# A change to a kernel

A Trainium2 kernel in Tile for eight cores. Each change is traced through the code before it is run; then its result is given, and at the end why.

## The inputs

From the reference program:

~~~python
kernel_name = 'mk_conv_preact_d1_conv_nchw384_9683d1'
_drawn_inputs = setup_float32
def setup_float32(seed: int = 0):
    np.random.seed(seed)
    _w = jnp.asarray
    def _rec_inputs():
        import jax
        import jax.numpy as jnp
        _gk = jax.random.key(0)
        x = -0.0002221 + 1 * jax.random.normal(jax.random.fold_in(_gk, 1), (16, 384, 64, 64), jnp.float32)
        return x
    x = _rec_inputs()
    def _L0_conv_setup():
        import jax, jax.numpy as jnp
        import numpy as np
        DIM = 384
        HEAD_DIM = 32
        NUM_HEADS = DIM // HEAD_DIM
        DOWN = 2
        EPS = 1e-12
        def conv1x1(x, w, b):
            y = jnp.einsum('oc,bchw->bohw', w, x)
            if b is not None:
                y = y + b[None, :, None, None]
            return y
        key = jax.random.key(0)
        ks = jax.random.split(key, 7)
        s = 1.0 / np.sqrt(DIM)
        x = jax.random.normal(ks[0], (16, DIM, 64, 64), dtype=jnp.float32)
        qk_w = jax.random.normal(ks[1], (2 * DIM, DIM), dtype=jnp.float32) * s
        qk_b = jax.random.normal(ks[2], (2 * DIM,), dtype=jnp.float32) * 0.02
        v_w = jax.random.normal(ks[3], (DIM, DIM), dtype=jnp.float32) * s
        v_b = jax.random.normal(ks[4], (DIM,), dtype=jnp.float32) * 0.02
        proj_w = jax.random.normal(ks[5], (DIM, DIM), dtype=jnp.float32) * s
        proj_b = jax.random.normal(ks[6], (DIM,), dtype=jnp.float32) * 0.02
        temperature = jnp.ones((NUM_HEADS, 1, 1), dtype=jnp.float32)
        return {'x': x, 'qk_w': qk_w, 'qk_b': qk_b, 'v_w': v_w, 'v_b': v_b, 'proj_w': proj_w, 'proj_b': proj_b, 'temperature': temperature}
    _L0_conv_all = _L0_conv_setup()
    _L0_conv_in = {k: v for k, v in _L0_conv_all.items() if k in ('qk_w', 'qk_b', 'v_w', 'v_b', 'proj_w', 'proj_b', 'temperature', )}
    del _L0_conv_all
    return {
        "x": x,
        "L0_conv_qk_w": _L0_conv_in["qk_w"],
        "L0_conv_qk_b": _L0_conv_in["qk_b"],
        "L0_conv_v_w": _L0_conv_in["v_w"],
        "L0_conv_v_b": _L0_conv_in["v_b"],
        "L0_conv_proj_w": _L0_conv_in["proj_w"],
        "L0_conv_proj_b": _L0_conv_in["proj_b"],
        "L0_conv_temperature": _L0_conv_in["temperature"],
    }
def setup_float32(seed=0):
    import zlib
    import numpy as np
    out = dict(_drawn_inputs(seed))
    spreads = {'L0_conv_temperature': (1.0, 0.6)}
    factors = {'L0_conv_qk_w': 36.521, 'L0_conv_qk_b': 64.0, 'L0_conv_v_b': 22.959}
    for name, (base, spread) in spreads.items():
        noise = np.random.default_rng([zlib.crc32(name.encode()), seed]).standard_normal(out[name].shape)
        drawn = base * np.exp(spread * noise) if base else spread * noise
        out[name] = jnp.asarray(drawn.astype(out[name].dtype))
    for name, factor in factors.items():
        out[name] = (out[name] * factor).astype(out[name].dtype)
    return out
def setup_inputs():
    return {k: jnp.asarray(v).astype(jnp.bfloat16) for k, v in setup_float32(0).items()}
~~~

## The kernel

This version passes the check below. Parts that the changes do not touch are left out, as marked.

~~~python
from concourse import bass, mybir
from concourse.libnrt import ArmIdentity, PhysicalAddress
from concourse.replica_groups import get_dma_mask_from_physical
BF = mybir.dt.bfloat16
F32 = mybir.dt.float32
ALU = mybir.AluOpType
AF = mybir.ActivationFunctionType
AX = mybir.AxisListType
ET = mybir.EngineType
C = 384
KC = 3
UPX = 1024
NU = 4
NB = 2
NPIX = 4096
NDS = 1024
NS = 8
FLOOR = (1e-12 / 32.0) ** 2
def input_shard_spec():
    return {"x": (("core_a", "core_b", "hbm"), None, None, None)}
def _arm_table():
    table = {}
    for k in range(512):
        arm = ArmIdentity(k, n=512)
        table[(arm.node_id_4, arm.logical)] = arm.pa
    return table
def kernel(tc, ins, outs):
# ... lines 28 to 32 left out
    p_w, p_b = ins["L0_conv_proj_w"], ins["L0_conv_proj_b"]
    temp = ins["L0_conv_temperature"]
    phys = _arm_table()
    xv = x.rearrange("b (k p) h w -> b p k (h w)", p=128)
    ov = out.rearrange("b (k p) h w -> b p k (h w)", p=128)
# ... lines 38 to 43 left out
    ):
        recv = [
            [rp.tile([128, 2, KC, 512], BF, name=f"recv_{s}_{j}") for j in range(2)]
            for s in range(1, 8)
        ]
        def ps(name, tag, shape=(128, 512), dt=F32):
            return psp.tile(list(shape), dt, name=name, tag=tag, bufs=1)
# ... lines 51 to 54 left out
        ) as cc:
# ... lines 56 to 58 left out
            first_tile = pp.tile([128, 2, KC, 256], BF, name="x_first")
            for b in range(NB):
# ... lines 61 to 63 left out
                for j, n in enumerate(cuts):
# ... lines 65 to 67 left out
                    else:
                        t = pp.tile([128, n // h, KC, h], BF, name=f"x_{b}_{j}")[:]
# ... lines 70 to 72 left out
            def halves(b):
                out_ = []
                for t, px, n in pieces[b]:
                    h = min(n, 512)
                    out_ += [(t[:, j], px + j * h, h) for j in range(n // h)]
                return out_
            wqk = pp.tile([128, 6, C], BF, name="wqk")
            wv = pp.tile([128, KC, C], BF, name="wv")
            pw = pp.tile([128, KC, C], BF, name="pw")
            bcol = pp.tile([128, 2 * KC], BF, name="bcol")
            vbc = pp.tile([128, KC], BF, name="vbc")
            pbc = pp.tile([128, KC], BF, name="pbc")
            tcol = pp.tile([128, KC], BF, name="tcol")
            def load_x(b):
                for ap, px, n in sorted(halves(b), key=lambda h: (h[2] == 256, h[1])):
                    nc.sync.dma_start(out=ap, in_=xv[b][:, :, px : px + n])
# ... lines 89 to 97 left out
            nc.sync.dma_start(out=pw[:], in_=p_w.rearrange("(t p) c -> p t c", p=128))
            nc.sync.dma_start(out=wv[:], in_=v_w.rearrange("(t p) c -> p t c", p=128))
            nc.sync.dma_start(out=vbc[:], in_=v_b.rearrange("(k p) -> p k", p=128))
            nc.sync.dma_start(out=pbc[:], in_=p_b.rearrange("(k p) -> p k", p=128))
            load_x(1)
            ident = pp.tile([128, 128], BF, name="ident")
            indt = pp.tile([128, KC, 32], F32, name="indt")
            indTt = pp.tile([128, C], BF, name="indTt")
            gst = [pp.tile([128, 2, 2], BF, name=f"gs{b}") for b in range(NB)]
            first_y = pp.tile([128, 2, KC, 256], BF, name="y_first")
            ones = pp.tile([128, 512], BF, name="ones")
            avg = pp.tile([128, 2, 128], BF, name="avg")
            eights = pp.tile([128, 1], BF, name="eights")
            xT = pp.tile([128, 2 * NU, 400], BF, name="xT")
            adiag = pp.tile([128, KC, 128], BF, name="adiag")
            wqkT = [pp.tile([128, KC, C], BF, name=f"ws{q}") for q in range(2)]
            T01 = [pp.tile([128, KC, NS], F32, name=f"T{b}") for b in range(NB)]
            T2s = [pp.tile([128, KC, 2, 2], F32, name=f"TT{b}") for b in range(NB)]
            tkd = pp.tile([128, KC, 128], BF, name="tkd")
            tqr = pp.tile([128, 128], BF, name="tqr")
            tcm = pp.tile([128, KC + 1, 2 * KC], BF, name="tcm")
            pTs = pp.tile([128, KC, C], BF, name="pTs")
            mask = pp.tile([128, 4, 32], F32, name="mask")
            indb = pp.tile([128, KC, 32], BF, name="indb")
            onesf = pp.tile([128, 1], F32, name="onesf")
# ... lines 123 to 127 left out
            for b in range(NB):
                nc.vector.memset(T01[b][:], 0.0)
                nc.vector.memset(T2s[b][:], 0.0)
                nc.vector.memset(gst[b][:], 0.0)
            nc.vector.memset(xT[:, :, C : C + 1], 1.0)
            nc.vector.memset(mask[:], 0.0)
            for g in range(4):
# ... lines 135 to 143 left out
            tcs = pp.tile([128, KC], F32, name="tcs")
            def make_indicators():
                nc.gpsimd.memset(indt[:], 1.0 / (12 * NPIX))
                nc.gpsimd.affine_select(
                    out=indt[:], in_=indt[:], compare_op=ALU.is_ge, fill=0.0,
                    base=0, pattern=[[128, KC], [-12, 32]], channel_multiplier=1,
                )
                nc.gpsimd.affine_select(
                    out=indt[:], in_=indt[:], compare_op=ALU.is_ge, fill=0.0,
                    base=11, pattern=[[-128, KC], [12, 32]], channel_multiplier=-1,
                )
                nc.gpsimd.tensor_scalar(indb[:], indt[:], 12.0 * NPIX, None, ALU.mult)
            pbf = pp.tile([128, KC], F32, name="pbf")
            def make_indicators_t():
                nc.gpsimd.memset(indTt[:], 1.0)
                nc.gpsimd.affine_select(
                    out=indTt[:], in_=indTt[:], compare_op=ALU.is_ge, fill=0.0,
                    base=0, pattern=[[1, C]], channel_multiplier=-12,
                )
                nc.gpsimd.affine_select(
                    out=indTt[:], in_=indTt[:], compare_op=ALU.is_ge, fill=0.0,
                    base=11, pattern=[[-1, C]], channel_multiplier=12,
                )
            def warm(n, tag, cols=512):
                t = ps("warm", tag)
                for _ in range(n):
                    nc.tensor.matmul(
                        t[:, 0:cols], lhsT=ones[:, 0:128], rhs=ones[:, 0:cols], start=True, stop=True
                    )
            def copy(eng, out_, in_):
                if eng is nc.scalar:
                    nc.scalar.copy(out_, in_)
                else:
                    eng.tensor_copy(out_, in_)
            def batch(b):
                first = b == 0
                sml = nc.gpsimd if first else nc.vector
                V = nc.vector
# ... lines 182 to 186 left out
                G = [ps(f"G{k}", f"A{k}") for k in range(KC)]
                rows = [
                    wp.tile([128, KC, 256], BF, name=f"rows{i}", tag="rows", bufs=3)
# ... lines 190 to 193 left out
                sqp = ps("sqp", "D1")
                proc = [*range(1, 2 * NU), 0] if first else [*range(2 * NU)]
                def square_tt(eng, i, ks, piece=None):
                    tag = "sq" if eng is nc.gpsimd else "sqv"
                    junk = wp.tile([128, len(ks), 512], BF, name=tag, tag=tag, bufs=3 if eng is nc.gpsimd else 2)
                    for j, (ap, off, n) in enumerate(spans[proc[i]]):
                        if piece not in (None, j):
                            continue
                        src, dst = ap[:, ks[0] : ks[-1] + 1, :], junk[:, :, off : off + n]
                        eng.tensor_tensor(dst, src, src, ALU.mult)
                        for d, k in enumerate(ks):
                            sqs.setdefault(i, []).extend(
                                (junk[:, d, off + m : off + m + 128], k) for m in range(0, n, 128)
                            )
                def square_act(i, k, piece=None):
                    junk = wp.tile([128, 512], BF, name="junka", tag="junka", bufs=1)
                    for j, (ap, off, n) in enumerate(spans[proc[i]]):
                        if piece in (None, j):
                            nc.scalar.activation(
                                junk[:, off : off + n], ap[:, k, :], AF.Square,
                                accum_out=T2[:, k, 0, 1:2] if piece == 0 else T[:, k, i + j : i + j + 1],
                            )
                def square_sum(i):
                    n = len(sqs[i])
                    for j, (sq, k) in enumerate(sqs[i]):
                        nc.tensor.matmul(
                            sqp[:, 0:32], lhsT=sq, rhs=indb[:, k, :],
                            start=(i == 0 and j == 0), stop=(i == last and j == n - 1), skip_group_check=True,
                        )
                def row_add(i, piece=None):
                    for j, (ap, off, n) in enumerate(spans[proc[i]]):
                        if piece not in (None, j):
                            continue
                        rv = ap.rearrange("p k (r a w) -> p k r a w", a=2, w=64)
                        dst = rows[i][:, :, off // 2 : (off + n) // 2].rearrange("p k (r w) -> p k r w", w=64)
                        V.tensor_tensor(dst, rv[:, :, :, 0], rv[:, :, :, 1], ALU.add)
                def fold(src, lo, n, dst, at):
                    h = n // 2
                    V.tensor_tensor(
                        dst[:, :, at : at + h], src[:, :, lo : lo + h], src[:, :, lo + h : lo + n], ALU.add
                    )
                def transp_shift(i):
                    tp = tps[i] = ps(f"tp{i}", ("B0", "B1", "D0")[i % 3])
                    nc.tensor.matmul(
                        tp[:, 0:C], lhsT=avg[:, 1], rhs=arow[:], start=True, stop=False, skip_group_check=True
                    )
                def transp(i):
                    if i < last:
                        tps[i] = ps(f"tp{i}", ("B0", "B1", "D0")[i % 3])
                    tp = tps[i]
                    for k in range(KC):
                        v = rows[i][:, k, :].rearrange("p (w e) -> p e w", e=2)
                        for j in range(2):
                            nc.tensor.matmul(
                                tp[:, k * 128 : (k + 1) * 128], lhsT=v[:, j], rhs=ident[:],
                                start=(j == 0 and i < last), stop=(j == 1), skip_group_check=i == last,
                            )
                def gram(i, cols=True, ks=range(KC)):
                    st, sp = i == 0, i >= 2 * NU - 2
                    skip = i == 2 * NU - 1
                    for k in ks:
                        nc.tensor.matmul(
                            G[k][:, k * 128 : C], lhsT=xT[:, i, k * 128 : (k + 1) * 128],
                            rhs=xT[:, i, k * 128 : C], start=st, stop=sp, skip_group_check=skip,
                        )
                        if cols:
                            col_sum(i, k)
                def col_sum(i, k):
                    nc.tensor.matmul(
                        sqp[:, 32 + k : 33 + k], lhsT=xT[:, i, k * 128 : (k + 1) * 128],
                        rhs=xT[:, i, C : C + 1],
                        start=(i == 0 and k == 0 and not first), stop=(i >= last - 1 and k == KC - 1),
                        skip_group_check=True,
                    )
                wT = [None] * KC
                def w_transpose(k, os=range(6)):
                    if wT[k] is None:
                        wT[k] = ps(f"wT{k}", ("B0", "B1", "D0")[k], (128, 2 * C), BF)
                    for o in os:
                        nc.tensor.transpose(
                            wT[k][:, o * 128 : (o + 1) * 128], wqk[:, o, k * 128 : (k + 1) * 128], ident[:]
                        )
                f64 = wp.tile([128, KC, 128], BF, name="f64", tag="f64", bufs=1)
                f32 = wp.tile([128, KC, 64], BF, name="f32", tag="f32", bufs=1)
                arow = wp.tile([128, C], BF, name="arow", tag="arow", bufs=1)
                a8 = wp.tile([128, KC], F32, name="a8", tag="a8", bufs=2)
                a7 = wp.tile([128, KC], F32, name="a7", tag="a7", bufs=2)
                def shifted(i):
                    V.tensor_tensor(xT[:, i, 0:C], tps[i][:, 0:C], arow[:], ALU.subtract)
                for i in range(last):
# ... lines 284 to 302 left out
                    elif i > 1:
# ... lines 304 to 317 left out
                        if i == 4:
                            V.tensor_copy(a8[:], ac[:, 0:KC])
                            sml.tensor_scalar(a7[:], a8[:], 0.875, None, ALU.mult)
                i, r7 = last, rows[last]
                if first:
                    row_add(i, 0)
# ... lines 324 to 331 left out
                    gram(i - 1, ks=(1, 2))
                    square_sum(i - 1)
                    square_tt(nc.gpsimd, i, [2], 1)
                    square_tt(V, i, [0], 1)
                    fold(r7, 0, 256, f64, 0)
# ... lines 337 to 354 left out
                if first:
                    make_indicators_t()
                    nc.gpsimd.tensor_scalar(tcs[:], tcol[:], float(2**30), None, ALU.mult)
                    nc.gpsimd.tensor_copy(pbf[:], pbc[:])
                    sqc = wp.tile([128, 32], F32, name="sqc", tag="sqc", bufs=1)
                    V.tensor_copy(sqc[:], sqp[:, 0:32])
                copy(nc.scalar if first else V, xT[:, last, 0:C], tps[last][:, 0:C])
                w_transpose(0, range(KC, 2 * KC))
                gram(last, False)
                wraw = wp.tile([128, C], BF, name="wraw", tag="wraw", bufs=1)
                nc.scalar.copy(wraw[:], wT[0][:, C : 2 * C])
                sc = wp.tile([128, KC], F32, name="sc", tag="sc", bufs=2)
                ssh = wp.tile([128, KC], F32, name="ssh", tag="ssh", bufs=2)
                sml.tensor_tensor(sc[:], T2[:, :, 0, 0], T2[:, :, 1, 0], ALU.add)
                sml.tensor_tensor(ssh[:], sc[:], a8[:], ALU.subtract)
                gp = ps("gp", "D0")
                for k in range(KC):
                    nc.tensor.matmul(
                        gp[0:32, 0:4], lhsT=indt[:, k, :], rhs=T2[:, k].rearrange("p j t -> p (j t)"),
                        start=(k == 0), stop=(k == KC - 1),
                    )
                if first:
                    nc.tensor.matmul(
                        gp[0:32, 1:2], lhsT=sqc[:], rhs=onesf[:], start=False, stop=True,
                        skip_group_check=True,
                    )
                Gc = wp.tile([128, KC, C], BF, name="Gc", tag="Gc", bufs=1)
                def g_evac(k, eng):
                    copy(eng, Gc[:, k, k * 128 : C], G[k][:, k * 128 : C])
                g_evac(0, nc.scalar)
                g_evac(1, nc.scalar)
                gs = wp.tile([32, 4], F32, name="gs", tag="gs", bufs=2)
                V.tensor_reduce(gs[:, 0:2], gp[0:32, 0:4].rearrange("p (j t) -> p t j", t=2), AX.X, ALU.add)
# ... lines 388 to 391 left out
                gh = gst[b][0:32]
                V.tensor_scalar(gs[:, 2:3], gs[:, 2:3], 0.0, 1e-5, ALU.min, ALU.subtract)
                V.tensor_copy(gh[:, 0, 0:1], gs[:, 0:1])
                nc.scalar.activation(gs[:, 3:4], gs[:, 2:3], AF.Ln, scale=-1.0)
                V.tensor_tensor(gh[:, 1, 0:1], gs[:, 0:1], gh[:, 0, 0:1], ALU.subtract)
                nc.scalar.activation(gh[:, 0, 1:2], gs[:, 3:4], AF.Exp, scale=-0.5)
                low = ps("low", "C0", (128, 2 * C), BF)
# ... lines 399 to 406 left out
                bp = ps("bp", "D1")
                for k in range(KC):
                    for j in range(2):
                        nc.tensor.matmul(
                            bp[:, 2 * k : 2 * k + 2], lhsT=indTt[:, k * 128 : (k + 1) * 128],
                            rhs=gst[b][:, j, :], start=(j == 0), stop=(j == 1),
                        )
                mr = wp.tile([128, KC, 2], F32, name="mr", tag="mr", bufs=2)
                V.tensor_copy(mr[:].rearrange("p k t -> p (k t)"), bp[:, 0:6])
                w_transpose(2, range(KC))
                nc.scalar.copy(Gc[:, 1, 0:128], low[:, 0:128])
                nc.scalar.copy(Gc[:, 2, 0:256], low[:, 128:384])
                ws = wqkT
                def w_scale(eng, part, k):
                    src = wraw[:] if (part, k) == (1, 0) else wT[k][:, part * C : (part + 1) * C]
                    if eng is nc.scalar:
                        nc.scalar.activation(ws[part][:, k, :], src, AF.Copy, scale=mr[:, k, 1:2])
                    else:
                        V.tensor_scalar(ws[part][:, k, :], src, mr[:, k, 1:2], None, ALU.mult)
                uf = wp.tile([128, KC], F32, name="uf", tag="uf", bufs=2)
                ub = wp.tile([128, KC, 2], BF, name="ub", tag="ub", bufs=2)
                sml.tensor_scalar(ub[:, :, 1], ssh[:], 1.0 / NPIX, None, ALU.mult)
                sml.tensor_scalar(uf[:], sc[:], 1.0 / NPIX, None, ALU.mult)
                nm = wp.tile([128, KC, 2], BF, name="nm", tag="nm", bufs=2)
                nf = wp.tile([128, KC], F32, name="nf", tag="nf", bufs=2)
                sml.tensor_scalar(nf[:], mr[:, :, 0], -1.0, None, ALU.mult)
                sml.tensor_copy(nm[:, :, 0], nf[:])
                sml.tensor_tensor(nm[:, :, 1], nf[:], nm[:, :, 0], ALU.subtract)
                H = [wp.tile([128, KC, C], BF, name=f"H{p}", tag=f"H{p}", bufs=1) for p in range(2)]
                E = [wp.tile([128, KC, C], BF, name=f"E{p}", tag=f"E{p}", bufs=1) for p in range(2)]
                hp = [None, None]
                def h_one(part, k, c):
                    nc.tensor.matmul(
                        hp[part][c][:, 0:C], lhsT=Gc[:, k, c * 128 : (c + 1) * 128],
                        rhs=ws[part][:, k, :], start=(k == 0), stop=(k == KC - 1),
                    )
                def h0_col(c):
                    for k in range(c + 1):
                        nc.tensor.matmul(
                            hp[0][c][:, 0:C], lhsT=Gh[:, c, :] if k == c else Gc[:, k, c * 128 : (c + 1) * 128],
                            rhs=ws[0][:, k, :], start=(k == 0), stop=(k == c),
                        )
                def h_evac(part, c, eng):
                    if eng is nc.scalar:
                        nc.scalar.activation(H[part][:, c, :], hp[part][c][:, 0:C], AF.Copy, scale=(2 - part) / 16384)
                    else:
                        V.tensor_scalar(H[part][:, c, :], hp[part][c][:, 0:C], 1.0 / 16384, None, ALU.mult)
                def e_mul(part, c):
                    V.tensor_tensor(E[part][:, c, :], H[part][:, c, :], ws[part][:, c, :], ALU.mult)
                w_scale(V, 1, 0)
                w_scale(nc.scalar, 1, 1)
                w_scale(nc.scalar, 1, 2)
                hp[1] = [ps(f"H1{c}", ("A0", "D1", "A1")[c]) for c in range(KC)]
                def h_row(part, k, cs=range(KC)):
                    for c in cs:
                        h_one(part, k, c)
                h_row(1, 0)
                Gh = wp.tile([128, KC, 128], BF, name="Gh", tag="Gh", bufs=1)
                for k in range(KC):
                    sml.tensor_scalar(Gh[:, k, :], Gc[:, k, k * 128 : (k + 1) * 128], 0.5, None, ALU.mult)
                V.tensor_tensor(ub[:, :, 0], uf[:], mr[:, :, 0], ALU.subtract)
                w_scale(V, 0, 0)
                w_scale(V, 0, 1)
                if first:
                    wvs = wp.tile([128, KC, C], BF, name="wvs", tag="wvs", bufs=1)
                    def v_scale(eng, c, src):
                        if eng is nc.scalar:
                            nc.scalar.activation(wvs[:, c, :], src, AF.Copy, scale=mr[:, c, 1:2])
                        else:
                            V.tensor_scalar(wvs[:, c, :], src, mr[:, c, 1:2], None, ALU.mult)
                h_row(1, 1)
                h_row(1, 2)
                if first:
                    for e in range(KC):
                        nc.tensor.transpose(
                            low[:, C + e * 128 : C + (e + 1) * 128], wv[:, e, 256:384], ident[:]
                        )
                w_scale(V, 0, 2)
                if first:
                    v_scale(nc.scalar, 2, low[:, C : 2 * C])
# ... lines 487 to 500 left out
                tsq = wp.tile([128, KC, 2], F32, name="tsq", tag="tsq", bufs=2)
                tk2 = wp.tile([128, KC], F32, name="tk2", tag="tk2", bufs=1)
                tqs = wp.tile([128, 2, KC], F32, name="tqs", tag="tqs", bufs=2)
                tq2 = wp.tile([128, KC], BF, name="tq2", tag="tq2", bufs=1)
# ... lines 505 to 507 left out
                tkdg = wp.tile([128, KC, 128], BF, name="tkdg", tag="tkdg", bufs=1)
# ... lines 509 to 527 left out
                if first:
                    wvp = [ps(f"wvT{c}", ("A1", "A2")[c], (128, C), BF) for c in range(2)]
                    def wv_transpose(c):
                        for e in range(KC):
                            nc.tensor.transpose(
                                wvp[c][:, e * 128 : (e + 1) * 128], wv[:, e, c * 128 : (c + 1) * 128], ident[:]
                            )
# ... lines 535 to 544 left out
                if first:
                    vfirst = wp.tile([128, KC, 2, 256], BF, name="vfirst", tag="vfirst", bufs=1)
                    vp = [[None] * KC, [None] * KC]
                    def v_mm(q, e):
                        vp[q][e] = ps(f"v{q}{e}", (("A0", "A1", "A2"), ("B0", "B1", "D0"))[q][e])
                        for c in (2, 1, 0):
                            nc.tensor.matmul(
                                vp[q][e][:, 0:256], lhsT=wvs[:, c, e * 128 : (e + 1) * 128],
                                rhs=first_tile[:, q, c, :], start=(c == 2), stop=(c == 0),
                            )
# ... lines 555 to 562 left out
                S = ps("S", "D1")
                def s_main(gs):
                    for g in gs:
                        gsl = slice(32 * g, 32 * g + 32)
                        for d in range(KC):
                            hs = slice(d * 128 + 32 * g, d * 128 + 32 * g + 32)
                            for k in range(KC):
                                nc.tensor.matmul(
                                    S[gsl, 32 * d : 32 * d + 32], lhsT=ws[0][:, k, hs], rhs=H[1][:, k, hs],
                                    start=(k == 0 and d == 0), stop=False, skip_group_check=True,
                                )
# ... lines 574 to 613 left out
                nrm = wp.tile([128, 99], F32, name="nrm", tag="nrm", bufs=1)
                if first:
                    bv = wp.tile([128, KC], F32, name="bv", tag="bv", bufs=1)
                    def v_bias(j):
                        V.tensor_tensor(
                            bv[:], vbc[:] if j == 0 else bv[:],
                            bvp[:, 0:6].rearrange("p (e j) -> p e j", j=2)[:, :, j], ALU.add,
                        )
                    def v_evac(q, e):
                        nc.scalar.activation(
                            vfirst[:, e, q, :], vp[q][e][:, 0:256], AF.Identity, bias=bv[:, e : e + 1]
                        )
                def bc(t):
                    return t[:].unsqueeze(2).broadcast_to([128, KC, 32])
                L = wp.tile([128, KC, 32], F32, name="L", tag="L", bufs=1)
                def norm_ln(part, lo, hi):
                    V.tensor_scalar(nrm[:, lo:hi], part[:, 0 : hi - lo], FLOOR, None, ALU.max)
                    nc.scalar.activation(nrm[:, lo:hi], nrm[:, lo:hi], AF.Ln, scale=float(2**30))
                def norm_exp(lo, hi):
                    nc.scalar.activation(nrm[:, lo:hi], nrm[:, lo:hi], AF.Exp, scale=-0.5)
                norm_ln(nn, 0, 96)
# ... lines 635 to 643 left out
                mx = wp.tile([128, KC], F32, name="mx", tag="mx", bufs=1)
                V.tensor_reduce(mx[:], L[:], AX.X, ALU.max)
                if first:
                    bvp = ps("bvp", "C0")
                    for e in range(KC):
                        for c in range(KC):
                            nc.tensor.matmul(
                                bvp[:, 2 * e : 2 * e + 2], lhsT=wvs[:, c, e * 128 : (e + 1) * 128],
                                rhs=nm[:, c, :], start=(c == 0), stop=(c == KC - 1),
# ... lines 653 to 668 left out
                sm = wp.tile([128, KC], F32, name="sm", tag="sm", bufs=1)
# ... lines 670 to 677 left out
                PA = wp.tile([128, KC, C], BF, name="PA", tag="PA", bufs=1)
                pap = [ps(f"PA{e}", ("C0", "D1", "A0")[e]) for e in range(KC)]
# ... lines 680 to 689 left out
                        def y_mm(o, e):
                            nc.tensor.matmul(
                                pt[o][:, 0:256], lhsT=PA[:, e, o * 128 : (o + 1) * 128],
                                rhs=vfirst[:, e, q, :], start=(e == 0 and o != 1), stop=(e == KC - 1),
                            )
# ... lines 695 to 715 left out
                weff = wp.tile([128, KC, C], BF, name="weff", tag="weff", bufs=1)
                wep = [ps(f"We{c}", ("A1", "A2", "C0")[c]) for c in range(KC)]
                for c in range(KC):
                    for e in range(KC):
                        nc.tensor.matmul(
                            wep[c][:, 0:C], lhsT=wv[:, e, c * 128 : (c + 1) * 128], rhs=PA[:, e, :],
                            start=(e == 0), stop=(e == KC - 1),
                        )
                def w_evac(eng, c, lo, hi):
                    if eng is nc.scalar:
                        nc.scalar.activation(weff[:, c, lo:hi], wep[c][:, lo:hi], AF.Copy, scale=mr[:, c, 1:2])
                    else:
                        V.tensor_scalar(weff[:, c, lo:hi], wep[c][:, lo:hi], mr[:, c, 1:2], None, ALU.mult)
# ... lines 729 to 739 left out
                for o in range(KC):
                    for c in range(KC):
                        nc.tensor.matmul(
                            bps[:, 4 + 2 * o : 6 + 2 * o], lhsT=weff[:, c, o * 128 : (o + 1) * 128],
                            rhs=nm[:, c, :], start=(c == 0), stop=(c == KC - 1),
                        )
                bo = wp.tile([128, KC], F32, name="bo", tag="bo", bufs=2)
# ... lines 747 to 777 left out
            def parts(k, r):
                return KC if rounds[k][3] == 256 and r in (1, 2) else 1
            with tc.manual_schedule(engines={ET.SP, ET.Pool}):
                for arm in tc.SwitchCoreId([ET.Pool, ET.SP]):
                    r = arm.logical % 8
                    base = arm.logical - r
                    if r == 0:
                        cc.wait_entry_barrier(synchronizes=[t[:] for q in recv for t in q])
                        def store(i, px, n, src, o=slice(0, KC)):
                            h = min(n, 512)
                            for j in range(n // h):
                                lo = px + j * h
                                nc.sync.dma_start(out=ov[i][:, o, lo : lo + h], in_=src[:, j, o])
                        def own(k, o=slice(0, KC)):
                            b, t, px, n = rounds[k]
                            store(b, px, n, t, o)
                        def landing(s, k):
                            n = rounds[k][3]
                            h = min(n, 512)
                            flat = recv[s - 1][k % 2][:].rearrange("p h k w -> p (h k w)")
                            return flat[:, 0 : KC * n].rearrange("p (h k w) -> p h k w", k=KC, w=h)
                        own(0)
                        pending = []
                        def give_credit():
                            k, s = pending.pop(0)
                            peer = phys[(arm.node_id_4, base + s)]
                            mask = get_dma_mask_from_physical(arm.pa.phys, peer.phys)
                            cc.remote_sem_update(
                                credit[k % 2], pid=peer.pnc, routing_id=peer.rid,
                                dma_engine_mask=mask & -mask, release=[recv[s - 1][k % 2][:]],
                            )
# ... lines 809 to 825 left out
                    else:
                        root = phys[(arm.node_id_4, base)]
                        mask = get_dma_mask_from_physical(arm.pa.phys, root.phys)
                        for k, (b, t, px, n) in enumerate(rounds):
                            if k >= 2:
                                cc.wait_inc(credit[k % 2], 1, acquire=[], block_collective=True)
                            dst = recv[r - 1][k % 2][:].rearrange("p h k w -> p (h k w)")
                            src = t.rearrange("p h k w -> p (h k w)")
# ... lines 834 to 841 left out
~~~

## The check

Each version is built for the chip and then run in the instruction-level simulator with its race detector on. The run must end, and the outputs must be finite and agree with the reference within bounds. A version can fail by a data race, a semaphore race, a deadlock, NaN or inf, wrong values, a read of memory that it has not written, or a refusal by the build. The simulator fills memory that was never written with NaN and refuses most reads of bytes that still belong to an earlier tile. Tile gives a tile its slot at its first write; tiles of one tag take their slots in the order in which the code first writes them, while other ready work may be reordered; a deadlock over slots is found when the kernel is built.

## Change 1, to the kernel above

~~~diff
--- before.py
+++ after.py
@@ -33,8 +33,8 @@
     p_w, p_b = ins["L0_conv_proj_w"], ins["L0_conv_proj_b"]
     temp = ins["L0_conv_temperature"]
     phys = _arm_table()
-    xv = x.rearrange("b (k p) h w -> b p k (h w)", p=128)
-    ov = out.rearrange("b (k p) h w -> b p k (h w)", p=128)
+    xv = x.rearrange("b (p k) h w -> b p k (h w)", p=128)
+    ov = out.rearrange("b (p k) h w -> b p k (h w)", p=128)
     with (
         tc.sbuf_pool(name="persist", bufs=1) as pp,
         tc.sbuf_pool(name="work", bufs=1) as wp,
@@ -95,15 +95,13 @@
                     out=tcol[32 * g : 32 * g + 32, :],
                     in_=tv[g : g + 1, :].broadcast_to([32, KC]),
                 )
-            nc.sync.dma_start(out=pw[:], in_=p_w.rearrange("(t p) c -> p t c", p=128))
+            nc.sync.dma_start(out=pw[:], in_=p_w.rearrange("(p t) c -> p t c", p=128))
             nc.sync.dma_start(out=wv[:], in_=v_w.rearrange("(t p) c -> p t c", p=128))
             nc.sync.dma_start(out=vbc[:], in_=v_b.rearrange("(k p) -> p k", p=128))
-            nc.sync.dma_start(out=pbc[:], in_=p_b.rearrange("(k p) -> p k", p=128))
+            nc.sync.dma_start(out=pbc[:], in_=p_b.rearrange("(p k) -> p k", p=128))
             load_x(1)
             ident = pp.tile([128, 128], BF, name="ident")
-            indt = pp.tile([128, KC, 32], F32, name="indt")
-            indTt = pp.tile([128, C], BF, name="indTt")
-            gst = [pp.tile([128, 2, 2], BF, name=f"gs{b}") for b in range(NB)]
+            indt = pp.tile([128, 32, 4], F32, name="indt")
             first_y = pp.tile([128, 2, KC, 256], BF, name="y_first")
             ones = pp.tile([128, 512], BF, name="ones")
             avg = pp.tile([128, 2, 128], BF, name="avg")
@@ -112,13 +110,13 @@
             adiag = pp.tile([128, KC, 128], BF, name="adiag")
             wqkT = [pp.tile([128, KC, C], BF, name=f"ws{q}") for q in range(2)]
             T01 = [pp.tile([128, KC, NS], F32, name=f"T{b}") for b in range(NB)]
-            T2s = [pp.tile([128, KC, 2, 2], F32, name=f"TT{b}") for b in range(NB)]
+            T2s = [pp.tile([128, KC, 3, 2], F32, name=f"TT{b}") for b in range(NB)]
             tkd = pp.tile([128, KC, 128], BF, name="tkd")
             tqr = pp.tile([128, 128], BF, name="tqr")
             tcm = pp.tile([128, KC + 1, 2 * KC], BF, name="tcm")
             pTs = pp.tile([128, KC, C], BF, name="pTs")
             mask = pp.tile([128, 4, 32], F32, name="mask")
-            indb = pp.tile([128, KC, 32], BF, name="indb")
+            indb = pp.tile([128, 32], BF, name="indb")
             onesf = pp.tile([128, 1], F32, name="onesf")
             nc.scalar.preload_act_table_set("natural_log_exp_and_others")
             nc.vector.memset(ones[:], 1.0)
@@ -128,7 +126,6 @@
             for b in range(NB):
                 nc.vector.memset(T01[b][:], 0.0)
                 nc.vector.memset(T2s[b][:], 0.0)
-                nc.vector.memset(gst[b][:], 0.0)
             nc.vector.memset(xT[:, :, C : C + 1], 1.0)
             nc.vector.memset(mask[:], 0.0)
             for g in range(4):
@@ -146,24 +143,14 @@
                 nc.gpsimd.memset(indt[:], 1.0 / (12 * NPIX))
                 nc.gpsimd.affine_select(
                     out=indt[:], in_=indt[:], compare_op=ALU.is_ge, fill=0.0,
-                    base=0, pattern=[[128, KC], [-12, 32]], channel_multiplier=1,
+                    base=0, pattern=[[-4, 32], [0, 4]], channel_multiplier=1,
                 )
                 nc.gpsimd.affine_select(
                     out=indt[:], in_=indt[:], compare_op=ALU.is_ge, fill=0.0,
-                    base=11, pattern=[[-128, KC], [12, 32]], channel_multiplier=-1,
+                    base=3, pattern=[[4, 32], [0, 4]], channel_multiplier=-1,
                 )
-                nc.gpsimd.tensor_scalar(indb[:], indt[:], 12.0 * NPIX, None, ALU.mult)
+                nc.gpsimd.tensor_scalar(indb[:], indt[:, :, 0], 12.0 * NPIX, None, ALU.mult)
             pbf = pp.tile([128, KC], F32, name="pbf")
-            def make_indicators_t():
-                nc.gpsimd.memset(indTt[:], 1.0)
-                nc.gpsimd.affine_select(
-                    out=indTt[:], in_=indTt[:], compare_op=ALU.is_ge, fill=0.0,
-                    base=0, pattern=[[1, C]], channel_multiplier=-12,
-                )
-                nc.gpsimd.affine_select(
-                    out=indTt[:], in_=indTt[:], compare_op=ALU.is_ge, fill=0.0,
-                    base=11, pattern=[[-1, C]], channel_multiplier=12,
-                )
             def warm(n, tag, cols=512):
                 t = ps("warm", tag)
                 for _ in range(n):
@@ -211,13 +198,13 @@
                         if piece in (None, j):
                             nc.scalar.activation(
                                 junk[:, off : off + n], ap[:, k, :], AF.Square,
-                                accum_out=T2[:, k, 0, 1:2] if piece == 0 else T[:, k, i + j : i + j + 1],
+                                accum_out=T[:, k, i : i + 1] if piece is None else T2[:, k, 2 * piece, 1:2],
                             )
                 def square_sum(i):
                     n = len(sqs[i])
                     for j, (sq, k) in enumerate(sqs[i]):
                         nc.tensor.matmul(
-                            sqp[:, 0:32], lhsT=sq, rhs=indb[:, k, :],
+                            sqp[:, 0:32], lhsT=sq, rhs=indb[:],
                             start=(i == 0 and j == 0), stop=(i == last and j == n - 1), skip_group_check=True,
                         )
                 def row_add(i, piece=None):
@@ -271,7 +258,7 @@
                         wT[k] = ps(f"wT{k}", ("B0", "B1", "D0")[k], (128, 2 * C), BF)
                     for o in os:
                         nc.tensor.transpose(
-                            wT[k][:, o * 128 : (o + 1) * 128], wqk[:, o, k * 128 : (k + 1) * 128], ident[:]
+                            wT[k][:, o * 128 : (o + 1) * 128], wqk[:, o, k:C:KC], ident[:]
                         )
                 f64 = wp.tile([128, KC, 128], BF, name="f64", tag="f64", bufs=1)
                 f32 = wp.tile([128, KC, 64], BF, name="f32", tag="f32", bufs=1)
@@ -317,7 +304,7 @@
                                 )
                         if i == 4:
                             V.tensor_copy(a8[:], ac[:, 0:KC])
-                            sml.tensor_scalar(a7[:], a8[:], 0.875, None, ALU.mult)
+                            V.tensor_scalar(a7[:], a8[:], 0.875, None, ALU.mult)
                 i, r7 = last, rows[last]
                 if first:
                     row_add(i, 0)
@@ -329,10 +316,10 @@
                     transp_shift(i)
                     gram(i - 1, ks=(0,))
                     transp(i)
+                    square_sum(i - 1)
                     gram(i - 1, ks=(1, 2))
-                    square_sum(i - 1)
                     square_tt(nc.gpsimd, i, [2], 1)
-                    square_tt(V, i, [0], 1)
+                    square_act(i, 0, 1)
                     fold(r7, 0, 256, f64, 0)
                     square_tt(V, i, [1], 1)
                     fold(f64, 0, 128, f32, 0)
@@ -353,14 +340,12 @@
                 V.tensor_reduce(T2[:, :, 1, 0], f32[:], AX.X, ALU.add)
                 V.tensor_tensor(T2[:, :, 0, 0], sqp[:, 32:35], a7[:], ALU.add)
                 if first:
-                    make_indicators_t()
                     nc.gpsimd.tensor_scalar(tcs[:], tcol[:], float(2**30), None, ALU.mult)
                     nc.gpsimd.tensor_copy(pbf[:], pbc[:])
-                    sqc = wp.tile([128, 32], F32, name="sqc", tag="sqc", bufs=1)
-                    V.tensor_copy(sqc[:], sqp[:, 0:32])
+                    sqc = wp.tile([128, 32, 4], F32, name="sqc", tag="sqc", bufs=1)
+                    V.tensor_copy(sqc[:], sqp[:, 0:32].unsqueeze(2).broadcast_to([128, 32, 4]))
                 copy(nc.scalar if first else V, xT[:, last, 0:C], tps[last][:, 0:C])
                 w_transpose(0, range(KC, 2 * KC))
-                gram(last, False)
                 wraw = wp.tile([128, C], BF, name="wraw", tag="wraw", bufs=1)
                 nc.scalar.copy(wraw[:], wT[0][:, C : 2 * C])
                 sc = wp.tile([128, KC], F32, name="sc", tag="sc", bufs=2)
@@ -368,34 +353,34 @@
                 sml.tensor_tensor(sc[:], T2[:, :, 0, 0], T2[:, :, 1, 0], ALU.add)
                 sml.tensor_tensor(ssh[:], sc[:], a8[:], ALU.subtract)
                 gp = ps("gp", "D0")
-                for k in range(KC):
+                nc.tensor.matmul(
+                    gp[:, 0 : 6 * KC], lhsT=indt[:].rearrange("p g r -> p (g r)"),
+                    rhs=T2[:].rearrange("p k j t -> p (k j t)"), start=True, stop=True,
+                )
+                if first:
                     nc.tensor.matmul(
-                        gp[0:32, 0:4], lhsT=indt[:, k, :], rhs=T2[:, k].rearrange("p j t -> p (j t)"),
-                        start=(k == 0), stop=(k == KC - 1),
-                    )
-                if first:
-                    nc.tensor.matmul(
-                        gp[0:32, 1:2], lhsT=sqc[:], rhs=onesf[:], start=False, stop=True,
+                        gp[:, 1:2], lhsT=sqc[:].rearrange("p g r -> p (g r)"), rhs=onesf[:], start=False, stop=True,
                         skip_group_check=True,
                     )
+                gram(last, False)
                 Gc = wp.tile([128, KC, C], BF, name="Gc", tag="Gc", bufs=1)
                 def g_evac(k, eng):
                     copy(eng, Gc[:, k, k * 128 : C], G[k][:, k * 128 : C])
                 g_evac(0, nc.scalar)
                 g_evac(1, nc.scalar)
-                gs = wp.tile([32, 4], F32, name="gs", tag="gs", bufs=2)
-                V.tensor_reduce(gs[:, 0:2], gp[0:32, 0:4].rearrange("p (j t) -> p t j", t=2), AX.X, ALU.add)
+                gs = wp.tile([128, 4], F32, name="gs", tag="gs", bufs=2)
+                V.tensor_reduce(
+                    gs[:, 0:2], gp[:, 0 : 6 * KC].rearrange("p (m t) -> p t m", t=2), AX.X, ALU.add
+                )
                 V.scalar_tensor_tensor(
                     out=gs[:, 2:3], in0=gs[:, 0:1], scalar=gs[:, 0:1], in1=gs[:, 1:2],
                     op0=ALU.mult, op1=ALU.subtract,
                 )
-                gh = gst[b][0:32]
                 V.tensor_scalar(gs[:, 2:3], gs[:, 2:3], 0.0, 1e-5, ALU.min, ALU.subtract)
-                V.tensor_copy(gh[:, 0, 0:1], gs[:, 0:1])
                 nc.scalar.activation(gs[:, 3:4], gs[:, 2:3], AF.Ln, scale=-1.0)
-                V.tensor_tensor(gh[:, 1, 0:1], gs[:, 0:1], gh[:, 0, 0:1], ALU.subtract)
-                nc.scalar.activation(gh[:, 0, 1:2], gs[:, 3:4], AF.Exp, scale=-0.5)
-                low = ps("low", "C0", (128, 2 * C), BF)
+                nc.scalar.activation(gs[:, 3:4], gs[:, 3:4], AF.Exp, scale=-0.5)
+                mean, rstd = gs[:, 0:1], gs[:, 3:4]
+                low = ps("low", "C0", (128, C), BF)
                 w_transpose(1, range(KC, 2 * KC))
                 w_transpose(2, range(KC, 2 * KC))
                 g_evac(2, V)
@@ -404,34 +389,28 @@
                 nc.tensor.transpose(low[:, 256:384], Gc[:, 1, 256:384], ident[:])
                 w_transpose(0, range(KC))
                 w_transpose(1, range(KC))
-                bp = ps("bp", "D1")
-                for k in range(KC):
-                    for j in range(2):
-                        nc.tensor.matmul(
-                            bp[:, 2 * k : 2 * k + 2], lhsT=indTt[:, k * 128 : (k + 1) * 128],
-                            rhs=gst[b][:, j, :], start=(j == 0), stop=(j == 1),
-                        )
-                mr = wp.tile([128, KC, 2], F32, name="mr", tag="mr", bufs=2)
-                V.tensor_copy(mr[:].rearrange("p k t -> p (k t)"), bp[:, 0:6])
                 w_transpose(2, range(KC))
+                if first:
+                    wvp2 = ps("wvT2", "A2", (128, C), BF)
+                    for e in range(KC):
+                        nc.tensor.transpose(wvp2[:, e * 128 : (e + 1) * 128], wv[:, e, 2:C:KC], ident[:])
                 nc.scalar.copy(Gc[:, 1, 0:128], low[:, 0:128])
                 nc.scalar.copy(Gc[:, 2, 0:256], low[:, 128:384])
                 ws = wqkT
                 def w_scale(eng, part, k):
                     src = wraw[:] if (part, k) == (1, 0) else wT[k][:, part * C : (part + 1) * C]
                     if eng is nc.scalar:
-                        nc.scalar.activation(ws[part][:, k, :], src, AF.Copy, scale=mr[:, k, 1:2])
+                        nc.scalar.activation(ws[part][:, k, :], src, AF.Copy, scale=rstd)
                     else:
-                        V.tensor_scalar(ws[part][:, k, :], src, mr[:, k, 1:2], None, ALU.mult)
-                uf = wp.tile([128, KC], F32, name="uf", tag="uf", bufs=2)
+                        V.tensor_scalar(ws[part][:, k, :], src, rstd, None, ALU.mult)
                 ub = wp.tile([128, KC, 2], BF, name="ub", tag="ub", bufs=2)
                 sml.tensor_scalar(ub[:, :, 1], ssh[:], 1.0 / NPIX, None, ALU.mult)
-                sml.tensor_scalar(uf[:], sc[:], 1.0 / NPIX, None, ALU.mult)
-                nm = wp.tile([128, KC, 2], BF, name="nm", tag="nm", bufs=2)
-                nf = wp.tile([128, KC], F32, name="nf", tag="nf", bufs=2)
-                sml.tensor_scalar(nf[:], mr[:, :, 0], -1.0, None, ALU.mult)
-                sml.tensor_copy(nm[:, :, 0], nf[:])
-                sml.tensor_tensor(nm[:, :, 1], nf[:], nm[:, :, 0], ALU.subtract)
+                V.tensor_scalar(ub[:, :, 0], sc[:], 1.0 / NPIX, mean, ALU.mult, ALU.subtract)
+                nm = wp.tile([128, 2], BF, name="nm", tag="nm", bufs=2)
+                nf = wp.tile([128, 1], F32, name="nf", tag="nf", bufs=2)
+                sml.tensor_scalar(nf[:], mean, -1.0, None, ALU.mult)
+                sml.tensor_copy(nm[:, 0:1], nf[:])
+                sml.tensor_tensor(nm[:, 1:2], nf[:], nm[:, 0:1], ALU.subtract)
                 H = [wp.tile([128, KC, C], BF, name=f"H{p}", tag=f"H{p}", bufs=1) for p in range(2)]
                 E = [wp.tile([128, KC, C], BF, name=f"E{p}", tag=f"E{p}", bufs=1) for p in range(2)]
                 hp = [None, None]
@@ -464,26 +443,19 @@
                 Gh = wp.tile([128, KC, 128], BF, name="Gh", tag="Gh", bufs=1)
                 for k in range(KC):
                     sml.tensor_scalar(Gh[:, k, :], Gc[:, k, k * 128 : (k + 1) * 128], 0.5, None, ALU.mult)
-                V.tensor_tensor(ub[:, :, 0], uf[:], mr[:, :, 0], ALU.subtract)
                 w_scale(V, 0, 0)
                 w_scale(V, 0, 1)
                 if first:
                     wvs = wp.tile([128, KC, C], BF, name="wvs", tag="wvs", bufs=1)
                     def v_scale(eng, c, src):
                         if eng is nc.scalar:
-                            nc.scalar.activation(wvs[:, c, :], src, AF.Copy, scale=mr[:, c, 1:2])
+                            nc.scalar.activation(wvs[:, c, :], src, AF.Copy, scale=rstd)
                         else:
-                            V.tensor_scalar(wvs[:, c, :], src, mr[:, c, 1:2], None, ALU.mult)
+                            V.tensor_scalar(wvs[:, c, :], src, rstd, None, ALU.mult)
+                if first:
+                    v_scale(nc.scalar, 2, wvp2[:])
                 h_row(1, 1)
                 h_row(1, 2)
-                if first:
-                    for e in range(KC):
-                        nc.tensor.transpose(
-                            low[:, C + e * 128 : C + (e + 1) * 128], wv[:, e, 256:384], ident[:]
-                        )
-                w_scale(V, 0, 2)
-                if first:
-                    v_scale(nc.scalar, 2, low[:, C : 2 * C])
                 tp = ps("tcol", "C0")
                 for j in (3, 4, 5, 0, 1, 2):
                     part, d = divmod(j, KC)
@@ -530,7 +502,7 @@
                     def wv_transpose(c):
                         for e in range(KC):
                             nc.tensor.transpose(
-                                wvp[c][:, e * 128 : (e + 1) * 128], wv[:, e, c * 128 : (c + 1) * 128], ident[:]
+                                wvp[c][:, e * 128 : (e + 1) * 128], wv[:, e, c:C:KC], ident[:]
                             )
                 h_evac(0, 0, nc.scalar)
                 e_mul(0, 0)
@@ -649,7 +621,7 @@
                         for c in range(KC):
                             nc.tensor.matmul(
                                 bvp[:, 2 * e : 2 * e + 2], lhsT=wvs[:, c, e * 128 : (e + 1) * 128],
-                                rhs=nm[:, c, :], start=(c == 0), stop=(c == KC - 1),
+                                rhs=nm[:], start=(c == 0), stop=(c == KC - 1),
                             )
                     for q, e in ((0, 0), (0, 1), (0, 2), (1, 0)):
                         v_mm(q, e)
@@ -718,14 +690,14 @@
                 for c in range(KC):
                     for e in range(KC):
                         nc.tensor.matmul(
-                            wep[c][:, 0:C], lhsT=wv[:, e, c * 128 : (c + 1) * 128], rhs=PA[:, e, :],
+                            wep[c][:, 0:C], lhsT=wv[:, e, c:C:KC], rhs=PA[:, e, :],
                             start=(e == 0), stop=(e == KC - 1),
                         )
                 def w_evac(eng, c, lo, hi):
                     if eng is nc.scalar:
-                        nc.scalar.activation(weff[:, c, lo:hi], wep[c][:, lo:hi], AF.Copy, scale=mr[:, c, 1:2])
+                        nc.scalar.activation(weff[:, c, lo:hi], wep[c][:, lo:hi], AF.Copy, scale=rstd)
                     else:
-                        V.tensor_scalar(weff[:, c, lo:hi], wep[c][:, lo:hi], mr[:, c, 1:2], None, ALU.mult)
+                        V.tensor_scalar(weff[:, c, lo:hi], wep[c][:, lo:hi], rstd, None, ALU.mult)
                 w_evac(V, 0, 0, C)
                 w_evac(nc.scalar, 1, 0, C)
                 w_evac(V, 2, 0, C)
@@ -741,7 +713,7 @@
                     for c in range(KC):
                         nc.tensor.matmul(
                             bps[:, 4 + 2 * o : 6 + 2 * o], lhsT=weff[:, c, o * 128 : (o + 1) * 128],
-                            rhs=nm[:, c, :], start=(c == 0), stop=(c == KC - 1),
+                            rhs=nm[:], start=(c == 0), stop=(c == KC - 1),
                         )
                 bo = wp.tile([128, KC], F32, name="bo", tag="bo", bufs=2)
                 V.tensor_tensor(bo[:], bps[:, 0:KC], pbc[:], ALU.add)
~~~

### Trace

1. The diff in order.
   - `xv`, `ov`: channel c goes from k*128+p to 3p+k.
   - `pw`, `pbc` loads take the same p-major order; `wv`, `vbc` loads stay.
   - `indt` becomes [128,32,4]; `indTt`, `gst` and their fills go; `T2s` becomes [128,3,3,2]; `indb` becomes [128,32].
   - The affine selects get new patterns.
   - `square_act` gets new accumulator columns; `square_sum` uses one `indb`.
   - `w_transpose` reads `k:C:KC`.
   - `a7` moves to Vector; `square_sum(i - 1)` moves up; `square_tt(V, i, [0], 1)` becomes `square_act(i, 0, 1)`.
   - `sqc` becomes [128,32,4]; `gp` (bank D0) spans 128 partitions by 18 columns; `gram(last, False)` moves below it.
   - `gs` gets 128 rows; `mean`, `rstd` replace `mr`; `bp` (D1) goes; `low` (C0) halves; `wvp2` (A2) is new.
   - `ub`, `nm`, `nf` are rebuilt, `uf` goes.
   - After `h_row(1, 2)` the transposes into `low`, `w_scale(V, 0, 2)` and the old `v_scale` go; `v_scale` from `wvp2` is added before `h_row(1, 1)`.
   - `wv_transpose`, `wep`, `bvp` and `bps` take strided columns or the single `nm`.

2. Do the groups still hold 12 consecutive channels? Partition p holds 3p, 3p+1, 3p+2, so group g is partitions 4g to 4g+3. The first select keeps p-4g >= 0, the second 3-p+4g >= 0. For p=0, g=0; for p=66, g=16; for p=127, g=31. The four replicas r make a 128-column block-diagonal operand. It closes.

3. Does every weight use the new input order? `wqk[:, o, k:C:KC]` names columns k, k+3, up to k+381, which is 128 columns, all inside 384. Row p of the transpose is channel 3p+k. `wv[:, e, c:C:KC]` does the same. Output rows of v and qk keep the old order, and `pw` rows follow `ov`. The indices agree.

4. Are the statistics complete? `T2` is [128,3,3,2], 18 columns, zeroed by the memset. Means use slots (0,0) and (1,0); slot (2,0) stays zero. `square_act(i, 0, 1)` writes `T2[:, 0, 2, 1:2]`, a zeroed column apart from the piece 0 column. The reduction views 18 columns as nine pairs, so every slot is summed. A unit with `piece is None` and two spans would overwrite one T column, but the lines that choose units are left out.

5. Does `gp` accumulate properly? The first matmul has start=True and writes columns 0:18 in D0 on all four quadrants. The second has start=False on column 1. The Trainium skill's PSUM page says a matmul without the first flag adds where the bit is set, and the bit was just set. `sqc` copies each group value to four columns, so output partition 4g+r gets group g. It closes.

6. Banks: `tps[7]` uses index 7 % 3 = 1, so B1. D0 held `tps[5]`, then `gp`, then `wT[2]`, whose first write follows the `gs` reduction in code and waits for it by tag. `wvp2` takes A2 after `g_evac(2, V)` reads G2. `low` needs 384 columns and has 384. `gram(last, False)` after `gp` changes only its place relative to the `gp` matmuls; the order in banks A0 to A2 stays. No overlap is found.

7. Operand legality: `V.tensor_scalar(ub[:, :, 0], sc[:], 1.0 / NPIX, mean, ...)` has one fp32 pointer scalar [128,1]. The added `wvp2` transposes go BF to BF, and `rstd` is written by the Exp before it is used as scale. GpSimd reads only `mean`, `ssh`, `nf` and `Gc`, all in SBUF. It closes.

8. Who writes each sixth of `ws` before its read? `ws = wqkT` are two persistent tiles [128,3,384]. Calls in the new text:
   - `w_scale(V, 1, 0)`, `w_scale(nc.scalar, 1, 1)`, `w_scale(nc.scalar, 1, 2)`: part 1 is complete.
   - `w_scale(V, 0, 0)`, `w_scale(V, 0, 1)`: part 0, k = 0 and 1.
   - `w_scale(V, 0, 2)`: removed, and no added line in the diff contains it.

   Is it only moved? The header `-464,26 +443,19` matches the lines printed: 26 old and 19 new. The new block runs `v_scale(nc.scalar, 2, wvp2[:])`, `h_row(1, 1)`, `h_row(1, 2)`, `tp = ps("tcol", "C0")`. The call is gone. `v_scale` writes `wvs`, another tile.

9. Could some other line fill `wqkT[0][:, 2, :]`? The printed memsets touch `ones`, `T01`, `T2s`, `xT` and `mask`. A left-out unchanged line would have had to write this row already in the old version, beside the removed call; no printed line does.

10. Is that row read? `h0_col(c)` with c=2 runs k=0,1,2 and uses `rhs=ws[0][:, k, :]`; at k=2 it reads 384 unwritten BF columns on 128 partitions. `s_main` reads `lhsT=ws[0][:, k, hs]` for every k including 2. The `V.scalar_tensor_tensor` that writes `E[0][:, 2, :]` multiplies `hp[0][2]` by `ws[0][:, 2, :]`. In batch 0 nothing has written that third of the persistent tile. The bytes are NaN-filled and would spread through S, the softmax, PA and the output.

11. Weighing: the missing write is met in batch 0 on every schedule, since no instruction produces the row. Reordering cannot help. It comes before any output comparison. The other hunks close where their deciding lines are printed. The forecast is a failure at the first matmul that reads row 2 of `ws[0]`, as a read of never-written SBUF; NaN is its consequence and the second candidate label.

Verdict before the run: it reads memory that it has not written, or goes out of bounds (chance of passing: 4 in 100).

### Result

The version read memory that it had not written, or went out of bounds.

~~~text
concourse.bass_interp.WorkerFailure: Worker process crashed during simulation: 1 (exit code 1), 2 (exit code 1), 3 (exit code 1), 4 (exit code 1), 5 (exit code 1), 6 (exit code 1), 7 (exit code 1), 8 (exit code 1)
Worker 1 raised RuntimeError: Attempt to read data for sbuf tensor ws0_174 (id: 44) accessed memory that's uninitialized
(The other workers' errors are in this exception's `raised`, and on stderr.)
~~~

## Trying a fix

Steps 8 to 10 found this fault. Worker 1's message names `ws0_174`, the tile `wqkT[0]`, whose row 2 lost its writer `w_scale(V, 0, 2)`. A repair must write that row before its readers; after `h_row(1, 2)`, the old place, source `wT[2]` is ready.

~~~diff
--- before.py
+++ after.py
@@ -457,4 +457,5 @@
                 h_row(1, 1)
                 h_row(1, 2)
+                w_scale(V, 0, 2)
                 tp = ps("tcol", "C0")
                 for j in (3, 4, 5, 0, 1, 2):
~~~

The restored call fills all 384 columns of the third row of `ws[0]` in both batches, from `wT[2]` in bank D0, with `rstd` already written. It adds no tile and no byte. The risk is a second fault that the read hid: the channel order or the statistics in left-out lines. The printed lines show none, so a pass is likely. Chance of passing: 88 in 100.

The patched version passed the check.

The run confirms that the missing writer was the fault and that no second one lay behind it in the simulator; the patched version was not run on a chip. The patch cures the fault and gives up no part of the change. The place directly after `w_scale(V, 0, 1)` would also do by the printed lines. The pass covers the hunks together and proves none of them alone.

## Why change 1 failed

The rule is the checker's: most reads of SBUF that nothing has written, this one included, are refused, whatever the order of the other work. Before the change each of the six (part, k) pairs of `w_scale` had its call, so every row of both persistent tiles was filled before use.

A chip would be harmed too: by the code, the scaled weights for that third of the input channels never reach the tile in either batch, so the matmuls would use leftover bytes (not run).

The trace in hindsight. The deciding step is 8, which listed the writer calls and found (0, 2) gone.

Step 7 is false in "GpSimd reads only `mean`, `ssh`, `nf` and `Gc`": in batch 0, among others, `sml` also reads `T2`, `sc`, `a8` and `nm`, and `nc.gpsimd` reads `indt`, `tcol`, `pbc` and, in `square_tt`, the x pieces. All lie in SBUF.

Step 9 is false in "The printed memsets touch `ones`, `T01`, `T2s`, `xT` and `mask`": `make_indicators` also fills `indt`. None fills `wqkT`.

Steps 9 and 10 rested partly on left-out lines: other possible writers, the calls of `h0_col` and `s_main`, and the operands of the `V.scalar_tensor_tensor`. The result and the passing patch settle the missing write. The message gives neither row nor instruction. Step 4 left the choice of square units open; the pass of the patched version settles it for the simulator.

To carry over. When a change removes, moves or rewrites lines that fill a tile, list every writer of that tile in the new text, row by row, and match the list against every row that is read. A filled PSUM source does not show that its copy to SBUF survived.
